# Selective scan, windowed attention, gated feed-forward and routed experts

A Trainium2 kernel in raw Bass, and a series of changes to it. Each change is traced through the code, then its result is given.

The kernel runs a selective state-space layer, windowed attention with a gated feed-forward part, and a routed expert layer over 8 sequences of 512 rows. Each engine walks the same list of units from `units(it)`, with the lanes "pre", "scan", "attn" and "finish" working on neighbouring sequences, while `EARLY_AT` adds the routing units and the 40 expert tiles to the first turns. For each of the 16 states, the scalar engine makes the decays `dA`, the gpsimd engine makes `dBu` and later `hc`, the vector engine scans, and the tensor engine sums the results into `y_bank`. Expert weights pass through a ring of five buffers, `wx`, loaded by the sync engine, with three PSUM banks for the matmuls. Order between engines comes from counted semaphores such as `s_h`, `s_dA`, `s_wx` and `s_myc`.

## The inputs

The reference program's inputs, by name, type and shape:

~~~text
L0_attn_hidden_states: float32 [8, 512, 128]
L0_attn_in_proj_w: float32 [512, 128]
L0_attn_conv_w: float32 [256, 1, 4]
L0_attn_conv_b: float32 [256]
L0_attn_x_proj_w: float32 [96, 256]
L0_attn_dt_proj_w: float32 [256, 64]
L0_attn_dt_proj_b: float32 [256]
L0_attn_dt_ln_w: float32 [64]
L0_attn_b_ln_w: float32 [16]
L0_attn_c_ln_w: float32 [16]
L0_attn_A_log: float32 [256, 16]
L0_attn_D: float32 [256]
L0_attn_out_proj_w: float32 [128, 256]
L0_ffn_gate_w: float32 [8, 128]
L0_ffn_gate_b: float32 [8]
L0_ffn_expert_bias: float32 [8]
L0_ffn_w1: float32 [8, 128, 512]
L0_ffn_b1: float32 [8, 512]
L0_ffn_w2: float32 [8, 512, 128]
L0_ffn_b2: float32 [8, 128]
L1_attn_Wq: float32 [128, 128]
L1_attn_bq: float32 [128]
L1_attn_Wk: float32 [128, 128]
L1_attn_bk: float32 [128]
L1_attn_Wv: float32 [128, 128]
L1_attn_bv: float32 [128]
L1_attn_Wo: float32 [128, 128]
L1_attn_bo: float32 [128]
L1_ffn_w_gate: int32 [384, 128]
L1_ffn_w_up: int32 [384, 128]
L1_ffn_w_down: int32 [128, 384]
~~~

## The kernel

This version passes the check below. Parts that the changes do not touch are left out, as marked.

~~~python
from contextlib import ExitStack
import numpy as np
import concourse.bass as bass
from concourse import mybir
F32 = mybir.dt.float32
BF16 = mybir.dt.bfloat16
I32 = mybir.dt.int32
U32 = mybir.dt.uint32
ALU = mybir.AluOpType
ACT = mybir.ActivationFunctionType
AX_X = mybir.AxisListType.X
P = 128
B, L, H = 8, 512, 128
NT = L // P
I, N, R, KC = 256, 16, 64, 4
NH = I // P
E, FF = 8, 512
FC = FF // P
HEADS, HD = 16, 8
WIN = 32
GQ = 32
G = L // GQ
KW = GQ + 2 * WIN
RG = 4
HID = 384
HC = HID // P
LN_EPS = 1e-5
RMS_EPS = 1e-6
NEG = -1e30
XW = R + 2 * N
TT = B * NT
MG = 4
NM = -(-(TT + E - 1) // MG) * MG
PACK = {}
# ... lines 35 to 43 left out
PACK_W = _at
ROUTE_SLOTS, ROUTE_TILES = 22, 25
RING = 4
MOE_BANKS = 3
WX_RING = 5
WX_B1, WX_W2, WX_B2 = FF, FF + FC, FF + FC + FC * H
WX = WX_B2 + H
CONSTS, FFN_CONSTS = 18, 20
MOE_AT = 4
SLOTS = 28
ATTN_AT = 10
FFN_AT = {12: 0, 16: 1, 20: 2}
PRE_AT = {0: ["xnT"], 1: ["hs0"], 2: ["hs1"], 3: ["conv0", "zg0"], 4: ["conv1", "sg0"], 5: ["conv2", "zg1"],
# ... lines 57 to 61 left out
FINISH_AT = {0: ["attnT"], 1: ["fin"], 2: ["finT0", "finT1"]}
# ... lines 63 to 98 left out
PLAN_AT = plan()
PLAN = [unit for units in PLAN_AT for unit in units]
LEAD = [("stats", 0), ("stats", 1), ("norm", 0), ("stats", 2), ("norm", 1)]
def early():
    at = {}
    def put(turn, slot, *units):
        at.setdefault((turn, slot), []).extend(units)
    for k in range(B):
        if k + 3 < B:
            put(-1, k, ("stats", k + 3))
        if k + 2 < B:
            put(-1, k, ("norm", k + 2))
        put(-1, k, ("xT", k))
        if k > 0:
            put(-1, k, ("gate", k - 1))
    put(-1, B, ("gate", B - 1))
    put(-1, B + 1, ("pick", 0))
    put(-1, B + 2, ("count", 0))
    put(-1, B + 3, ("place", 0))
    put(-1, 14, ("scatter", 0))
    put(0, MOE_AT, ("gather", 0), ("xt", 0))
    for m in range(NM + 2):
        slot = MOE_AT + m * (SLOTS - MOE_AT) // (NM + 2)
        if m >= 2:
            put(0, slot, ("add", m - 2))
        if m + 1 < NM:
            put(0, slot, ("xt", m + 1))
        if m < NM:
            put(0, slot, ("up", m))
        if 1 <= m <= NM:
            put(0, slot, ("down", m - 1))
    put(1, 0, ("clear", 0), ("rows", 0))
    return at
EARLY_AT = early()
# ... lines 133 to 153 left out
def program(nc, hidden, pack, wx_d, ffn_d, xn_d, xs_d, ys_d, bc_d, out):
    ctx = ExitStack()
    with ctx:
        def sb(name, shape, dt=F32):
            return ctx.enter_context(nc.sbuf_tensor(name, shape, dt))
        def bank(name):
            return ctx.enter_context(nc.psum_tensor(name, [P, 512], F32))
        def sem(name):
            return ctx.enter_context(nc.semaphore(name))
        pk = sb("pk", [P, PACK_W])
        def pc(name, rows=P):
            a, z = PACK[name]
            return pk[0:rows, a:z]
# ... lines 167 to 187 left out
        xnT = sb("xnT", [P, L])
        hs = sb("hs", [P, NH, L + KC])
        u = sb("u", [P, NH, L])
        xsq = sb("xsq", [P, NT, XW])
# ... lines 192 to 196 left out
        dtT = sb("dtT", [XW, L])
        bcr = [sb(f"bcr{k}", [P, 2, L]) for k in range(RING)]
        dc = sb("dc", [P, NH, L])
        z = [sb(f"z{k}", [P, NH, L]) for k in range(2)]
        th = sb("th", [P, NH, L])
        tg = sb("tg", [P, NH, L])
        dt = [sb(f"dt{k}", [P, NH, L])[:] for k in range(2)]
        dtu = [sb(f"dtu{k}", [P, NH, L])[:] for k in range(2)]
        sg = [sb(f"sg{k}", [P, NH, L])[:] for k in range(2)]
        drl_all = sb("drl", [P, NH, L])
        drl = drl_all[:]
        dab, de, dw, dln = z[0][:], z[1][:], th[:], tg[:]
        yg = dtu
        dBu = [sb(f"dBu{k}", [P, NH, L]) for k in range(2)]
        rbuf = sb("rbuf", [P, NH, L])
        hst = [sb(f"hst{k}", [P, NH, L]) for k in range(2)]
        hc = [sb(f"hc{k}", [P, NH, L]) for k in range(2)]
        logits = rbuf[:, 0, 0:TT * E].rearrange("p (t e) -> p t e", e=E)
        leq = rbuf[:, 0, TT * E:2 * TT * E].rearrange("p (t e) -> p t e", e=E)
        lcand = rbuf[:, 1, 0:TT * E].rearrange("p (t e) -> p t e", e=E)
        lmax = sb("lmax", [P, TT])
        onehot = sb("onehot", [P, TT, E], BF16)
        ones_t = sb("ones_t", [P, TT * E])
# ... lines 220 to 226 left out
        slot_b = sb("slot_b", [P, NT], U32)
        tile_f = sb("tile_f", [P, NM])
        tile_e = sb("tile_e", [P, NM], I32)
        outT = sb("outT", [P, L])
        x1r = sb("x1r", [P, NT, H])
# ... lines 232 to 263 left out
        tot, upto, slot_e = by_expert[0:3]
        tile_cmp = qT[:, 0:NM * E].rearrange("p (t e) -> p t e", e=E)
        q_flat = qbd[:].rearrange("p g h q -> p (g h q)")
        a_flat = attn_all[:].rearrange("p g r h d -> p (g r h d)")
        p_flat = pT_all[:].rearrange("p k q -> p (k q)")
        wx = [t[:, 0:WX] for t in (q_flat, a_flat, p_flat, k_flat, v_flat)]
        xg = [t[:, 3 * L:4 * L].rearrange("p (j d) -> p j d", d=H) for t in (q_flat, a_flat)]
        xgT = [p_flat[:, 3 * L + k * P:3 * L + (k + 1) * P] for k in range(MOE_BANKS)]
        h_T = [fh[:, k, :] for k in range(MOE_BANKS)]
        ys = [y_out[:], fsg[:].rearrange("p (j d) -> p j d", d=H)]
        work = [bank("work0"), bank("work1")]
        work1 = bank("work1_l1")
        dA = ctx.enter_context(nc.psum_tensor("dA", [P, NH, L], F32))
        y_bank = [bank("y_bank0"), bank("y_bank1")]
        more = bank("more")
        bank0 = work[0]
        bank1 = [work[1], work1, more]
        gates2d = more[:, 0:TT * E]
        gates_bank = gates2d.rearrange("p (t e) -> p t e", e=E)
        rank2d, tot_bank = y_bank[0][:, 0:TT * E], y_bank[1][:, 0:TT * E]
        rank_bank = rank2d
        moe_bank = bank1
        s_pack, s_ffn = sem("pack_in"), sem("ffn_in")
        s_const = sem("const_ready")
        s_constp = sem("constp_ready")
        s_expa = sem("expa_ready")
        s_xin, s_xres, s_out = sem("x_in_landed"), sem("x_res_landed"), sem("out_stored")
# ... lines 291 to 337 left out
        def seq(dram, b):
            if isinstance(b, int):
                return dram[b, :, :].rearrange("(j p) d -> p j d", p=P)
            return dram[bass.ds(b, 1), :, :].rearrange("o (j p) d -> p (o j) d", p=P)
        def tiles(dram, i):
            if isinstance(i, int):
                return dram[i, :, :, :].rearrange("j p d -> p j d")
            return dram[bass.ds(i, 1), :, :, :].rearrange("o j p d -> p (o j) d")
        def full0(eng, b, key):
            eng.wait_ge(s_full0, b * L0_N + L0_USES.index(key) + 1)
        def take0(eng, b, key):
            before(eng, s_free0, b * L0_N + L0_USES.index(key))
        def done0(eng, b, key):
            eng.wait_ge(s_free0, b * L0_N + L0_USES.index(key) + 1)
        def w1k(key):
            return bank1[L1_BANK[key]]
        def free1(key):
            return s_free1[L1_BANK[key]]
        def full1(eng, b, key):
            eng.wait_ge(s_full1, b * L1_N + L1_USES.index(key) + 1)
        def take1(eng, b, key):
            before(eng, free1(key), b * L1_PER[L1_BANK[key]] + L1_NO[key])
        def done1(eng, b, key):
            before(eng, free1(key), b * L1_PER[L1_BANK[key]] + L1_NO[key] + 1)
# ... lines 362 to 369 left out
        def before(eng, s, n):
            if isinstance(n, int) and n <= 0:
                return
            eng.wait_ge(s, n)
# ... lines 374 to 382 left out
        def units(it):
            for slot in range(SLOTS):
                for lane, name, k in PLAN_AT[slot]:
                    b = it + {"pre": 1, "scan": 0, "attn": -1, "finish": -2}[lane]
                    if name == "rows" and isinstance(b, int) and b == 0:
                        b = B
                    if not isinstance(b, int) or 0 <= b < B:
                        yield name, k, b
                if isinstance(it, int):
                    for name, k in EARLY_AT.get((it, slot), []):
                        yield name, k, 0
        @block.sync
        def _(sp):
            def x_load(k):
                sp.dma_start(xa[k % 4], seq(hidden, k)).then_inc(s_xa[k % 4], 16)
# ... lines 398 to 403 left out
            def weights(m):
                e = sp.value_load(tile_e[0:1, m:m + 1], min_val=0, max_val=E - 1)
                sp.dma_start(wx[m % WX_RING], wx_d[:, bass.ds(e, 1), :].rearrange("p o c -> p (o c)")).then_inc(
                    s_wx[m % WX_RING], 16)
            def early(name, k):
                if name == "norm":
                    sp.wait_ge(s_axn, (k + 1) * NT)
                    sp.dma_start(seq(xn_d, k), xna[k]).then_inc(s_xast[k], 16)
                    if k + 4 < B:
                        x_load(k + 4)
                    if k == 0:
                        sp.wait_ge(s_xast[0], 16)
                        sp.dma_start(x_in[:], seq(xn_d, 0)).then_inc(s_xin, 16)
                elif name == "scatter":
                    sp.wait_ge(s_route, ROUTE_TILES)
                    for m in range(3):
                        weights(m)
                elif name == "gather":
                    sp.wait_ge(s_scat, 16 * TT)
                    for k in range(B):
                        sp.wait_ge(s_xast[k], 16)
                    for r in range(2):
                        sp.dma_start(xg[r], tiles(xs_d, r)).then_inc(s_xg[r], 16)
                    for m in range(3, WX_RING):
                        weights(m)
                elif name == "xt":
                    r = k // MG
                    if k % MG == MG - 1 and r + 2 < NM // MG:
                        sp.wait_ge(s_xgT, k + 1)
                        sp.dma_start(xg[r % 2], tiles(xs_d, r + 2)).then_inc(s_xg[r % 2], 16)
                elif name == "add":
                    r = k // MG
                    if k + WX_RING < NM or k % MG == MG - 1:
                        sp.wait_ge(s_myc, k + 1)
                    if k + WX_RING < NM:
                        weights(k + WX_RING)
                    if k % MG == MG - 1:
                        sp.dma_start(tiles(ys_d, r), ys[r % 2]).then_inc(s_yst[r % 2], 16)
            def bc_rows(b, n):
                before(sp, s_hc, b * N + n - RING + 1)
                rows = bc_d[b:b + 1].rearrange("o (k n) t -> o n k t", k=2)
                sp.dma_start(bcr[n % RING][:], rows[:, n, :, :].to_broadcast([P, 2, L])).then_inc(s_bcr[n % RING], 16)
            def body(it, par):
                for name, k, b in units(it):
                    early(name, k)
# ... lines 449 to 474 left out
        def _(dve):
            v = nc.vector
            v.memset(minus_half[:], -0.5).then_inc(s_const, 1)
            v.memset(one[:], 1.0).then_inc(s_const, 1)
            v.memset(hs[:], 0.0).then_inc(s_const, 1)
            v.memset(xn1T[:], 0.0).then_inc(s_const, 1)
            v.memset(onesb[:], 1.0).then_inc(s_const, 1)
            v.memset(ones_t[:], 1.0).then_inc(s_const, 1)
            for k in range(2):
                v.memset(dA[:, k, :], 0.0).then_inc(s_const, 1)
            dve.wait_ge(s_const, 1)
            def stats_of(k):
                dve.wait_ge(s_xa[k % 4], k // 4 * 16 + 16)
                s = k % 2 * NT
                for j in range(NT):
                    v.bn_stats(stats[:, s + j, :], xa[k % 4][:, j, :]).then_inc(s_astat, 1)
                dve.wait_ge(s_astat, k * 9 + 4)
                before(dve, s_arstd, k - 1)
                v.memset(tick[:], 0.0)
                for j in range(NT):
                    v.bn_aggr(mv[:, s + j, :], stats[:, s + j, :]).then_inc(s_astat, 1)
                dve.wait_ge(s_astat, k * 9 + 8)
                v.tensor_scalar(var_e[:, s:s + NT], mv[:, s:s + NT, 1], LN_EPS, None, ALU.add).then_inc(s_astat, 1)
# ... lines 498 to 506 left out
            a = PACK["conv_w"][0]
            v.tensor_scalar(half_c[:], pk[:, a:a + NH * (KC + 1)], 0.5, None, ALU.mult).then_inc(s_const, 1)
            a = PACK["in_proj"][0]
            v.tensor_scalar(pk[:, a + I:a + 2 * I], pk[:, a + I:a + 2 * I], 0.5, None, ALU.mult).then_inc(s_const, 1)
            v.tensor_copy(identb[:], pc("ident")).then_inc(s_const, 1)
            v.tensor_copy(bandb[:], pc("band").rearrange("p (v k) -> p v k", v=3).unsqueeze(2)
                          .to_broadcast([P, 3, RG, KW])).then_inc(s_const, 1)
            v.tensor_copy(belowb[:], pc("below")).then_inc(s_const, 1)
            for h in range(NH):
                v.tensor_scalar(diag_d[:, h, :], pc("ident"), pc("d")[:, h:h + 1], None, ALU.mult).then_inc(s_const, 1)
            v.tensor_tensor(gate_row[:], pc("gate_b"), pc("expert_b"), ALU.add).then_inc(s_const, 1)
            v.tensor_scalar(bq_s[:], pc("bq"), float(HD) ** -0.5, None, ALU.mult).then_inc(s_const, 1)
            dve.wait_ge(s_expa, 1)
            v.tensor_scalar(neg_a[:], exp_a[:].rearrange("p (h n) -> p h n", h=NH), -1.0, None, ALU.mult).then_inc(s_const, 1)
            dve.wait_ge(s_ffn, 16)
            v.tensor_scalar(ffn[:], ffn_i, 1.0 / 127.0, None, ALU.mult).then_inc(s_const, 1)
            dve.wait_ge(s_const, FFN_CONSTS - 1)
            v.tensor_scalar(ffn[:, 0, :], ffn[:, 0, :], 0.5, None, ALU.mult).then_inc(s_const, 1)
            dve.wait_ge(s_const, FFN_CONSTS)
            route_no = [0]
            def routed(ins):
# ... lines 528 to 530 left out
            def pick():
                dve.wait_ge(s_agate, B)
                dve.wait_ge(s_zero, 16)
                routed(v.tensor_tensor(logits, gates_bank, gate_row[:].unsqueeze(1).to_broadcast([P, TT, E]), ALU.add))
                routed(v.tensor_reduce(lmax[:], logits, AX_X, ALU.max))
# ... lines 536 to 565 left out
            def early(name, k):
                if name == "stats":
                    stats_of(k)
                elif name == "norm":
                    norm_of(k)
                elif name == "pick":
                    pick()
                elif name == "place":
                    place()
                elif name == "add":
                    r, j = divmod(k, MG)
                    dve.wait_ge(s_mdn, k + 1)
                    if j == 0 and r >= 2:
                        dve.wait_ge(s_yst[r % 2], 16 * (r // 2))
                    v.tensor_tensor(ys[r % 2][:, j, :], moe_bank[k % MOE_BANKS][:, 0:H],
                                    wx[k % WX_RING][:, WX_B2:WX], ALU.add).then_inc(s_myc, 1)
                elif name == "clear":
                    dve.wait_ge(s_myc, NM)
                    v.memset(kT[:], 0.0).then_inc(s_clear, 1)
                    v.memset(vw, 1.0).then_inc(s_clear, 1)
            def step(n, b, par):
                dve.wait_ge(s_dBu, b * N + n + 1)
                dve.wait_ge(s_dA, (b * N + n + 1) * NH)
                before(dve, s_hc, b * N + n - 1)
                v.tensor_tensor_scan(hst[n % 2][:].rearrange("p h t -> p (h t)"),
                                     dA[:].rearrange("p h t -> p (h t)"),
                                     dBu[n % 2][:].rearrange("p h t -> p (h t)"), 0.0,
                                     ALU.mult, ALU.add).then_inc(s_h, 1)
            def conv(k, b):
                for h in range(NH):
                    src = hs[:, h, k:k + L]
                    w = half_c[:, h * KC + k:h * KC + k + 1]
                    if k == 0:
                        done0(dve, b, f"hs{h}")
                        before(dve, s_de, b)
                        v.tensor_scalar(z[0][:, h, :], src, w, half_c[:, NH * KC + h:NH * KC + h + 1],
                                        ALU.mult, ALU.add).then_inc(s_conv, 1)
                    else:
                        dve.wait_ge(s_conv, b * NH * KC + (k - 1) * NH + h + 1)
                        v.scalar_tensor_tensor(z[k % 2][:, h, :], src, w, z[(k - 1) % 2][:, h, :],
                                               ALU.mult, ALU.add).then_inc(s_conv, 1)
            def pre(name, b, par):
                if name.startswith("conv"):
                    conv(int(name[4:]), b)
                elif name in ("sg0", "sg1"):
                    h = int(name[2:])
                    dve.wait_ge(s_tg, b * NH + h + 1)
                    before(dve, s_yg, (b - 1) * NH)
                    v.scalar_tensor_tensor(sg[par][:, h, :], tg[:, h, :], 1.0, bank0[:],
                                           ALU.add, ALU.mult).then_inc(s_free0, 1)
                elif name == "u":
                    before(dve, s_ys, (b - 1) * (N + 1) + 1)
                    for h in range(NH):
                        dve.wait_ge(s_th, b * NH + h + 1)
                        v.scalar_tensor_tensor(u[:, h, :], th[:, h, :], 1.0, z[1][:, h, :],
                                               ALU.add, ALU.mult).then_inc(s_u, 1)
                elif name == "ss":
                    dve.wait_ge(s_xsq, b + 1)
                    for k, (a, w) in enumerate(((0, R), (R, N), (R + N, N))):
                        v.tensor_reduce(ss[:, :, k], xsq[:, :, a:a + w], AX_X, ALU.add).then_inc(s_ss, 1)
                    dve.wait_ge(s_ss, b * 5 + 3)
                    v.tensor_tensor(ms[:], ss[:], pc("rms_n").unsqueeze(1).to_broadcast([P, NT, 3]),
                                    ALU.mult).then_inc(s_ss, 1)
                    dve.wait_ge(s_ss, b * 5 + 4)
                    v.tensor_scalar(ms[:], ms[:], RMS_EPS, None, ALU.add).then_inc(s_ss, 1)
                elif name == "xdr":
                    dve.wait_ge(s_rr, b + 1)
                    before(dve, s_bc3, b)
                    xd = bank0[:, 0:NT * XW].rearrange("p (j c) -> p j c", c=XW)
                    for k, (a, w) in enumerate(((0, R), (R, N), (R + N, N))):
                        last = v.tensor_tensor(xdr[:, :, a:a + w], xd[:, :, a:a + w],
                                               rr[:, :, k:k + 1].to_broadcast([P, NT, w]), ALU.mult)
                        last.then_inc(s_free0 if k == 2 else s_xdr, 1)
                elif name in ("drl0", "drl1"):
                    h = int(name[3:])
                    dve.wait_ge(s_dab, b * NH + h + 1)
                    v.tensor_scalar(drl[:, h, :], bank0[:], pc("dt_b")[:, h:h + 1], 0.0,
                                    ALU.add, ALU.max).then_inc(s_free0, 1)
                elif name == "dw":
                    dve.wait_ge(s_de, b + 1)
                    v.tensor_scalar(dw, de, 1.0, None, ALU.add).then_inc(s_dw, 1)
                    dve.wait_ge(s_dw, b + 1)
                    v.scalar_tensor_tensor(dc[:], dw, -1.0, de, ALU.add, ALU.subtract).then_inc(s_dc, 1)
                elif name == "dt":
                    dve.wait_ge(s_dc, b * 2 + 1)
                    dve.wait_ge(s_dln, b + 1)
                    v.tensor_tensor(dc[:], dln, dc[:], ALU.subtract).then_inc(s_dc, 1)
                    dve.wait_ge(s_dc, b * 2 + 2)
                    done0(dve, b, "dtp1")
                    v.tensor_tensor(dt[par], dc[:], drl, ALU.add).then_inc(s_dt, 1)
                elif name == "dtu":
                    dve.wait_ge(s_dt, b + 1)
                    dve.wait_ge(s_u, b * NH + NH)
                    if not isinstance(b, int) or b >= 2:
                        full1(dve, b - 2, "out")
                    v.tensor_tensor(dtu[par], dt[par], u[:], ALU.mult).then_inc(s_dtu, 1)
            def layer1(name, k, b, par):
                if name == "y_end":
                    dve.wait_ge(s_ys, b * (N + 1) + N + 1)
                    for h in range(NH):
                        v.tensor_tensor(dtu[par][:, h, :], y_bank[h][:], sg[par][:, h, :], ALU.mult).then_inc(s_yg, 1)
                elif name in ("outT0", "outT1"):
                    c = int(name[4:])
# ... lines 669 to 716 left out
                elif name in ("finT0", "finT1"):
                    c = int(name[4:])
                    full1(dve, b, name)
                    v.tensor_tensor(y_out[:, 2 * c:2 * c + 2, :], x1r[:, 2 * c:2 * c + 2, :],
                                    w1k(name)[:, 0:2 * P].rearrange("p (j d) -> p j d", j=2),
                                    ALU.add).then_inc(free1(name), 1)
            def body(it, par):
                for name, k, b in units(it):
                    if isinstance(it, int):
# ... lines 726 to 728 left out
                    elif name == "rows":
                        before(dve, s_moe, b * 16 * NT)
                        v.tensor_tensor(slot_b[:], slot_f[:, 4 * b:4 * b + 4] if isinstance(b, int) else
                                        slot_f[:, bass.ds(b * 4, 4)],
                                        one[:].to_broadcast([P, NT]), ALU.mult).then_inc(s_slot, 1)
                    else:
                        pre(name, b, 1 - par)
# ... lines 736 to 738 left out
        def _(act):
            s = nc.scalar
            act.wait_ge(s_pack, 16)
            s.activation(exp_a[:], pc("a_log"), ACT.Exp).then_inc(s_expa, 1)
            act.wait_ge(s_const, CONSTS)
            def early(name, k):
                if name == "xT":
                    act.wait_ge(s_axT, k + 1)
                    before(act, s_agate, k - 1)
                    s.activation(xaT[k % 2], bank1[k % 2][:], ACT.Copy).then_inc(s_axTc, 1)
                elif name == "xt":
                    act.wait_ge(s_xgT, k + 1)
                    before(act, s_mh, k - MOE_BANKS + 1)
                    s.activation(xgT[k % MOE_BANKS], moe_bank[k % MOE_BANKS][:, 0:P], ACT.Copy).then_inc(s_xgTc, 1)
                elif name == "up":
                    act.wait_ge(s_mh, k + 1)
                    act.wait_ge(s_const, FFN_CONSTS)
                    before(act, s_mdn, k - MOE_BANKS + 1)
                    for c in range(FC):
                        q = slice(c * P, (c + 1) * P)
                        last = s.activation(h_T[k % MOE_BANKS][:, q], moe_bank[k % MOE_BANKS][:, q], ACT.Relu,
                                            bias=wx[k % WX_RING][:, WX_B1 + c:WX_B1 + c + 1])
                    last.then_inc(s_mr, 1)
            def decays(n, b, par):
                if n == 0:
                    act.wait_ge(s_dt, b + 1)
                before(act, s_h, b * N + n)
                for h in range(NH):
                    s.activation(dA[:, h, 1:L], dt[par][:, h, 1:L], ACT.Exp,
                                 scale=neg_a[:, h, n:n + 1]).then_inc(s_dA, 1)
            def pre(name, b, par):
                if name == "xnT":
                    full0(act, b, name)
                    s.copy(xnT[:], bank0[:]).then_inc(s_free0, 1)
                elif name in ("hs0", "hs1"):
                    h = int(name[2:])
                    full0(act, b, name)
                    before(act, s_conv, b * NH * KC)
                    s.copy(hs[:, h, 1:1 + L], bank0[:]).then_inc(s_free0, 1)
                elif name in ("zg0", "zg1"):
                    h = int(name[2:])
                    full0(act, b, name)
                    before(act, s_dc, 2 * b)
                    s.activation(tg[:, h, :], bank0[:], ACT.Tanh).then_inc(s_tg, 1)
                elif name == "conv3":
                    for h in range(NH):
                        act.wait_ge(s_conv, b * NH * KC + (KC - 1) * NH + h + 1)
                        s.activation(th[:, h, :], z[1][:, h, :], ACT.Tanh).then_inc(s_th, 1)
                elif name == "xdbl":
                    full0(act, b, name)
                    before(act, s_ss, b * 5)
                    s.activation(xsq[:], bank0[:, 0:NT * XW].rearrange("p (j c) -> p j c", c=XW),
                                 ACT.Square).then_inc(s_xsq, 1)
                elif name == "dtT":
                    full0(act, b, name)
                    before(act, s_bcd, b * 16)
                    s.copy(dtT[:], bank0[0:XW, :]).then_inc(s_free0, 1)
                elif name in ("dtp0", "dtp1"):
                    h = int(name[3:])
                    full0(act, b, name)
                    s.activation(dab[:, h, :], bank0[:], ACT.Abs, bias=pc("dt_b")[:, h:h + 1]).then_inc(s_dab, 1)
                elif name == "de":
                    act.wait_ge(s_dab, b * NH + NH)
                    act.wait_ge(s_u, b * NH + NH)
                    s.activation(de, dab, ACT.Exp, scale=-1.0).then_inc(s_de, 1)
                elif name == "dln":
                    act.wait_ge(s_dw, b + 1)
                    s.activation(dln, dw, ACT.Ln).then_inc(s_dln, 1)
                elif name == "start":
                    decays(0, b, par)
            def layer1(name, k, b):
                if name == "out":
                    full1(act, b, name)
# ... lines 812 to 837 left out
                elif name == "exp":
# ... lines 839 to 841 left out
                    for r in range(RG):
                        last = s.activation(pexp[k % 2][:, r, :], w1k(f"s{k}")[:, r * KW:(r + 1) * KW], ACT.Exp,
                                            bias=nmax[:, k, r:r + 1])
                    last.then_inc(free1(f"s{k}"), 1)
# ... lines 846 to 848 left out
                elif name == "ffn":
                    full1(act, b, f"gate{k}")
                    s.activation(fth[:], w1k(f"gate{k}")[:], ACT.Tanh).then_inc(s_fth, 1)
                elif name == "attnT":
                    full1(act, b, name)
                    s.activation(attnT[:], w1k(name)[:], ACT.Identity, bias=pc("bv")).then_inc(free1(name), 1)
                elif name == "fin":
                    full1(act, b, name)
                    s.activation(finT[:], w1k(name)[:], ACT.Identity, bias=pc("bo")).then_inc(free1(name), 1)
            def body(it, par):
                for name, k, b in units(it):
                    if isinstance(it, int):
                        early(name, k)
                    if name == "spread":
                        if k + 1 < N:
                            decays(k + 1, b, par)
                    else:
                        pre(name, b, 1 - par)
                        layer1(name, k, b)
            iterations(act, body)
        @block.gpsimd
        def _(pool):
            g_ = nc.gpsimd
            g_.memset(rbuf[:], 0.0).then_inc(s_constp, 1)
            def zero_slots():
                pool.wait_ge(s_constp, 1)
                pool.dma_start(xs_d.rearrange("i j p d -> (i j p d)").rearrange("(q r n) -> q r n", q=P, n=L),
                               rbuf[:, 0:1, :].to_broadcast([P, NM * H // L, L])).then_inc(s_zero, 16)
            pool.wait_ge(s_const, 1)
            def early(name, k):
                if name == "stats":
                    if k == 3:
                        zero_slots()
                    s = k % 2 * NT
                    pool.wait_ge(s_astat, k * 9 + 9)
                    before(pool, s_axn, (k - 1) * NT)
                    g_.tensor_tensor(rstd[:, s:s + NT], var_e[:, s:s + NT], minus_half[:, 0:NT],
                                     ALU.pow).then_inc(s_arstd, 1)
                elif name == "scatter":
                    pool.wait_ge(s_route, ROUTE_SLOTS)
                    for t in range(TT):
                        g_.indirect_dma_start(xs_d.rearrange("i j p d -> (i j p) d"),
                                              bass.IndirectOffsetOnAxis(ap=slot_u[:, t:t + 1], axis=0),
                                              xna[t // NT][:, t % NT, :], None).then_inc(s_scat, 16)
            for name, k in LEAD:
                early(name, k)
            pool.wait_ge(s_const, CONSTS)
            def rows(b):
                if isinstance(b, int) and b == 0:
                    for k in range(2):
                        pool.wait_ge(s_yst[k], 16 * NM // MG // 2)
                pool.wait_ge(s_xres, b * 16 + 16)
                pool.wait_ge(s_slot, b + 1)
                g_.tensor_tensor(tick_p[:], one[:], one[:], ALU.mult)
                for j in range(NT):
                    g_.indirect_dma_start(x_res[:, j, :], None, ys_d.rearrange("i j p d -> (i j p) d"),
                                          bass.IndirectOffsetOnAxis(ap=slot_b[:, j:j + 1], axis=0),
                                          compute_op=ALU.add).then_inc(s_moe, 16)
            def bc(b):
                done0(pool, b, "xdbl")
                if not isinstance(b, int) or b >= 1:
                    full0(pool, b - 1, "dtT")
                g_.tensor_tensor(xdn[:], xdr[:], pc("ln_row").unsqueeze(1).to_broadcast([P, NT, XW]),
                                 ALU.mult).then_inc(s_bc3, 1)
            def times_b(b, n, par):
                if n == 0:
                    pool.wait_ge(s_dtu, b + 1)
                pool.wait_ge(s_bcr[n % RING], (b * (N // RING) + n // RING) * 16 + 16)
                before(pool, s_h, b * N + n - 1)
                g_.tensor_tensor(dBu[n % 2][:], dtu[par], bcr[n % RING][:, 0:1, :].to_broadcast([P, NH, L]),
                                 ALU.mult).then_inc(s_dBu, 1)
            def times_c(b, n):
                pool.wait_ge(s_h, b * N + n + 1)
                pool.wait_ge(s_bcr[n % RING], (b * (N // RING) + n // RING) * 16 + 16)
                before(pool, s_ys, b * (N + 1) + n)
                g_.tensor_tensor(hc[n % 2][:], hst[n % 2][:], bcr[n % RING][:, 1:2, :].to_broadcast([P, NH, L]),
                                 ALU.mult).then_inc(s_hc, 1)
            def body(it, par):
                for name, k, b in units(it):
                    if isinstance(it, int):
                        early(name, k)
                    if name == "step":
                        if k + 1 < N:
                            times_b(b, k + 1, par)
                        times_c(b, k)
                    elif name == "start":
                        times_b(b, 0, 1 - par)
                    elif name == "rows":
                        rows(b)
                    elif name == "ss":
                        pool.wait_ge(s_ss, b * 5 + 5)
                        g_.tensor_tensor(rr[:].rearrange("p j k -> p (j k)"), ms[:].rearrange("p j k -> p (j k)"),
                                         minus_half[:, 0:NT * 3], ALU.pow).then_inc(s_rr, 1)
                    elif name == "bc":
                        bc(b)
                    elif name == "ln_a":
                        pool.wait_ge(s_stat1, b * 9 + 9)
                        g_.tensor_tensor(rstd1[:], var1[:], minus_half[:, 0:NT], ALU.pow).then_inc(s_rstd1, 1)
                    elif name == "q":
                        done1(pool, b, "q")
                        g_.tensor_tensor(qbd[:], qT[:].rearrange("p (g q) -> p g q", q=GQ).unsqueeze(2)
                                         .to_broadcast([P, G, RG, GQ]),
                                         pc("heads").unsqueeze(1).unsqueeze(3).to_broadcast([P, G, RG, GQ]),
                                         ALU.mult).then_inc(s_qbd, 1)
            iterations(pool, body)
        @block.tensor
        def _(pe):
            t = nc.tensor
            ident = pc("ident")
            pe.wait_ge(s_pack, 16)
            pe.wait_ge(s_const, CONSTS)
            def early(name, k):
                if name == "xT":
                    before(pe, s_axTc, k - 1)
                    for j in range(NT):
                        pe.wait_ge(s_axn, k * NT + j + 1)
                        last = t.transpose(bank1[k % 2][:, j * P:(j + 1) * P], xna[k][:, j, :], ident)
                    last.then_inc(s_axT, 1)
                elif name == "gate":
                    pe.wait_ge(s_axTc, k + 1)
                    for j in range(NT):
                        a = (k * NT + j) * E
                        last = t.matmul(gates2d[:, a:a + E], xaT[k % 2][:, j * P:(j + 1) * P], pc("gate_w"),
                                        start=True, stop=True)
                    last.then_inc(s_agate, 1)
                elif name == "count":
                    pe.wait_ge(s_route, 6)
                    oh = onehot[:].rearrange("p t e -> p (t e)")
                    t.matmul(rank2d, belowb[:], oh, start=True, stop=True)
                    t.matmul(tot_bank, onesb[:], oh, start=True, stop=True).then_inc(s_count, 1)
                elif name == "xt":
                    r, j = divmod(k, MG)
                    pe.wait_ge(s_xg[r % 2], 16 * (r // 2) + 16)
                    before(pe, s_myc, k - MOE_BANKS + 1)
                    t.transpose(moe_bank[k % MOE_BANKS][:, 0:P], xg[r % 2][:, j, :], ident).then_inc(s_xgT, 1)
                elif name == "up":
                    pe.wait_ge(s_xgTc, k + 1)
                    pe.wait_ge(s_wx[k % WX_RING], 16 * (k // WX_RING) + 16)
                    for c in range(FC):
                        q = slice(c * P, (c + 1) * P)
                        last = t.matmul(moe_bank[k % MOE_BANKS][:, q], wx[k % WX_RING][:, q], xgT[k % MOE_BANKS],
                                        start=True, stop=True)
                    last.then_inc(s_mh, 1)
                elif name == "down":
                    pe.wait_ge(s_mr, k + 1)
                    for c in range(FC):
                        q = slice(c * P, (c + 1) * P)
                        last = t.matmul(moe_bank[k % MOE_BANKS][:, 0:H], h_T[k % MOE_BANKS][:, q],
                                        wx[k % WX_RING][:, WX_W2 + c * H:WX_W2 + (c + 1) * H],
                                        start=(c == 0), stop=(c == FC - 1))
                    last.then_inc(s_mdn, 1)
            def sum_y(b, n):
                if n == 0:
                    if isinstance(b, int) and b == 0:
                        pe.wait_ge(s_route, ROUTE_SLOTS)
                    before(pe, s_yg, NH * b)
                    for h in range(NH):
                        last = t.matmul(y_bank[h][:], diag_d[:, h, :], u[:, h, :], start=True, stop=False)
                    last.then_inc(s_ys, 1)
                pe.wait_ge(s_hc, b * N + n + 1)
                for h in range(NH):
                    last = t.matmul(y_bank[h][:], ident, hc[n % 2][:, h, :], start=False, stop=(n == N - 1))
                last.then_inc(s_ys, 1)
            def pre(name, b, par):
                if name == "xnT":
                    take0(pe, b, name)
                    pe.wait_ge(s_xin, b * 16 + 16)
                    for j in range(NT):
                        last = t.transpose(bank0[:, j * P:(j + 1) * P], x_in[:, j, :], ident)
                    last.then_inc(s_full0, 1)
                elif name in ("hs0", "hs1", "zg0", "zg1"):
                    k = ("hs0", "hs1", "zg0", "zg1").index(name)
                    take0(pe, b, name)
                    t.matmul(bank0[:], pc("in_proj")[:, k * P:(k + 1) * P], xnT[:], start=True,
                             stop=True).then_inc(s_full0, 1)
                elif name == "xdbl":
                    take0(pe, b, name)
                    pe.wait_ge(s_u, b * NH + NH)
                    for j in range(NT):
                        for h in range(NH):
                            last = t.matmul(bank0[:, j * XW:(j + 1) * XW], u[:, h, j * P:(j + 1) * P],
                                            pc("x_proj")[:, h * XW:(h + 1) * XW], start=(h == 0), stop=(h == NH - 1))
                    last.then_inc(s_full0, 1)
                elif name == "dtT":
                    take0(pe, b, name)
                    pe.wait_ge(s_bc3, b + 1)
                    for j in range(NT):
                        last = t.transpose(bank0[0:XW, j * P:(j + 1) * P], xdn[:, j, :], ident)
                    last.then_inc(s_full0, 1)
                elif name in ("dtp0", "dtp1"):
                    h = int(name[3:])
                    take0(pe, b, name)
                    t.matmul(bank0[:], pc("dt_proj", R)[:, h * P:(h + 1) * P], dtT[0:R, :], start=True,
                             stop=True).then_inc(s_full0, 1)
            def layer1(name, k, b, par):
                if name == "y_end":
                    sum_y(b, N - 1)
                elif name == "out":
                    take1(pe, b, name)
                    if isinstance(b, int) and b == 0:
                        pe.wait_ge(s_myc, NM)
                    pe.wait_ge(s_yg, NH * b + NH)
                    for h in range(NH):
# ... lines 1052 to 1117 left out
                elif name == "fin":
# ... lines 1119 to 1122 left out
                    t.matmul(w1k(name)[:], pc("wo"), attnT[:], start=False, stop=True).then_inc(s_full1, 1)
            def body(it, par):
                for name, k, b in units(it):
                    if isinstance(it, int):
# ... lines 1127 to 1134 left out
def kernel(**inputs):
# ... lines 1136 to 1139 left out
    def cols(m):
        return np.concatenate([m[i:i + P].reshape(P, -1) for i in range(0, m.shape[0], P)], axis=1)
    def rows(m):
        return np.concatenate([m, np.zeros((P - m.shape[0], m.shape[1]), m.dtype)], axis=0)
    def spread(m):
        return np.broadcast_to(m.reshape(1, -1), (P, m.size))
    q, k = np.arange(P)[:, None] % GQ, np.arange(KW)[None, :]
# ... lines 1147 to 1177 left out
    args = [nc.dram_tensor(n, m.shape, mybir.dt.from_np(m.dtype), kind="ExternalInput").ap() for n, m in arrays.items()]
    out = nc.dram_tensor("out", (B, L, H), F32, kind="ExternalOutput").ap()
    xn_d = nc.dram_tensor("xn_d", (B, L, H), F32, kind="Internal").ap()
    xs_d = nc.dram_tensor("xs_d", (NM // MG, MG, P, H), F32, kind="Internal").ap()
    ys_d = nc.dram_tensor("ys_d", (NM // MG, MG, P, H), F32, kind="Internal").ap()
    bc_d = nc.dram_tensor("bc_d", (B, 2 * N, L), F32, kind="Internal").ap()
# ... lines 1184 to 1187 left out
~~~

## The check

Each version is built for the chip and then run in the instruction-level simulator with its race detector on. The run must end, and the outputs must be finite and agree with the reference within bounds. A version can fail by a data race (a PSUM bank conflict among them), a semaphore race, a deadlock, NaN or inf, wrong values, a read of memory that it has not written, or a refusal by the build. The simulator fills memory that was never written with NaN and refuses most reads of bytes that still belong to an earlier tile.

## Change 1, to the kernel above

~~~diff
--- before.py
+++ after.py
@@ -207,7 +207,7 @@
         drl = drl_all[:]
         dab, de, dw, dln = z[0][:], z[1][:], th[:], tg[:]
         yg = dtu
-        dBu = [sb(f"dBu{k}", [P, NH, L]) for k in range(2)]
+        dA = [sb(f"dA{k}", [P, NH, L]) for k in range(2)]
         rbuf = sb("rbuf", [P, NH, L])
         hst = [sb(f"hst{k}", [P, NH, L]) for k in range(2)]
         hc = [sb(f"hc{k}", [P, NH, L]) for k in range(2)]
@@ -273,7 +273,7 @@
         ys = [y_out[:], fsg[:].rearrange("p (j d) -> p j d", d=H)]
         work = [bank("work0"), bank("work1")]
         work1 = bank("work1_l1")
-        dA = ctx.enter_context(nc.psum_tensor("dA", [P, NH, L], F32))
+        dBu = ctx.enter_context(nc.psum_tensor("dBu", [P, NH, L], F32))
         y_bank = [bank("y_bank0"), bank("y_bank1")]
         more = bank("more")
         bank0 = work[0]
@@ -481,7 +481,7 @@
             v.memset(onesb[:], 1.0).then_inc(s_const, 1)
             v.memset(ones_t[:], 1.0).then_inc(s_const, 1)
             for k in range(2):
-                v.memset(dA[:, k, :], 0.0).then_inc(s_const, 1)
+                v.memset(dA[k][:], 0.0).then_inc(s_const, 1)
             dve.wait_ge(s_const, 1)
             def stats_of(k):
                 dve.wait_ge(s_xa[k % 4], k // 4 * 16 + 16)
@@ -580,16 +580,21 @@
                     v.tensor_tensor(ys[r % 2][:, j, :], moe_bank[k % MOE_BANKS][:, 0:H],
                                     wx[k % WX_RING][:, WX_B2:WX], ALU.add).then_inc(s_myc, 1)
                 elif name == "clear":
-                    dve.wait_ge(s_myc, NM)
                     v.memset(kT[:], 0.0).then_inc(s_clear, 1)
                     v.memset(vw, 1.0).then_inc(s_clear, 1)
             def step(n, b, par):
+                if n == 0:
+                    dve.wait_ge(s_dtu, b + 1)
+                dve.wait_ge(s_bcr[n % RING], (b * (N // RING) + n // RING) * 16 + 16)
+                before(dve, s_h, b * N + n)
+                v.tensor_tensor(dBu[:], dtu[par], bcr[n % RING][:, 0:1, :].to_broadcast([P, NH, L]),
+                                ALU.mult).then_inc(s_dBu, 1)
                 dve.wait_ge(s_dBu, b * N + n + 1)
                 dve.wait_ge(s_dA, (b * N + n + 1) * NH)
                 before(dve, s_hc, b * N + n - 1)
                 v.tensor_tensor_scan(hst[n % 2][:].rearrange("p h t -> p (h t)"),
-                                     dA[:].rearrange("p h t -> p (h t)"),
-                                     dBu[n % 2][:].rearrange("p h t -> p (h t)"), 0.0,
+                                     dA[n % 2][:].rearrange("p h t -> p (h t)"),
+                                     dBu[:].rearrange("p h t -> p (h t)"), 0.0,
                                      ALU.mult, ALU.add).then_inc(s_h, 1)
             def conv(k, b):
                 for h in range(NH):
@@ -762,9 +767,9 @@
             def decays(n, b, par):
                 if n == 0:
                     act.wait_ge(s_dt, b + 1)
-                before(act, s_h, b * N + n)
+                before(act, s_h, b * N + n - 1)
                 for h in range(NH):
-                    s.activation(dA[:, h, 1:L], dt[par][:, h, 1:L], ACT.Exp,
+                    s.activation(dA[n % 2][:, h, 1:L], dt[par][:, h, 1:L], ACT.Exp,
                                  scale=neg_a[:, h, n:n + 1]).then_inc(s_dA, 1)
             def pre(name, b, par):
                 if name == "xnT":
@@ -859,7 +864,7 @@
                 for name, k, b in units(it):
                     if isinstance(it, int):
                         early(name, k)
-                    if name == "spread":
+                    if name == "step":
                         if k + 1 < N:
                             decays(k + 1, b, par)
                     else:
@@ -910,13 +915,6 @@
                     full0(pool, b - 1, "dtT")
                 g_.tensor_tensor(xdn[:], xdr[:], pc("ln_row").unsqueeze(1).to_broadcast([P, NT, XW]),
                                  ALU.mult).then_inc(s_bc3, 1)
-            def times_b(b, n, par):
-                if n == 0:
-                    pool.wait_ge(s_dtu, b + 1)
-                pool.wait_ge(s_bcr[n % RING], (b * (N // RING) + n // RING) * 16 + 16)
-                before(pool, s_h, b * N + n - 1)
-                g_.tensor_tensor(dBu[n % 2][:], dtu[par], bcr[n % RING][:, 0:1, :].to_broadcast([P, NH, L]),
-                                 ALU.mult).then_inc(s_dBu, 1)
             def times_c(b, n):
                 pool.wait_ge(s_h, b * N + n + 1)
                 pool.wait_ge(s_bcr[n % RING], (b * (N // RING) + n // RING) * 16 + 16)
@@ -928,11 +926,7 @@
                     if isinstance(it, int):
                         early(name, k)
                     if name == "step":
-                        if k + 1 < N:
-                            times_b(b, k + 1, par)
                         times_c(b, k)
-                    elif name == "start":
-                        times_b(b, 0, 1 - par)
                     elif name == "rows":
                         rows(b)
                     elif name == "ss":
~~~

The change moves `dBu` to one PSUM tensor that `step` fills on the vector engine, makes `dA` two SBUF buffers, issues `decays` at "step", and drops the `s_myc` wait from "clear". Two things are to be checked: whether the "clear" memsets follow every read of `wx` data sharing those bytes, and whether each `dA[n % 2]` is overwritten only after scan n-2 has read it.

`early()` puts "add" 39 in turn 0 at slot 4 + 41 * 24 // 42 = 27, and "clear" in turn 1 at slot 0. "add" 39 waits for `s_mdn` at 40. "down" 39 in turn waits for `s_mr` at 40, behind the last Relu that takes its bias from `wx`, and "up" 39 waited for `s_wx[4]` at 128, the eighth load. So loads, tensor reads and scalar reads are over by then. The adds themselves are the remaining readers; "step" 0 of turn 1 stands between them and "clear" and waits for `s_dBu` as raised by its own multiply on the vector engine, whose queue the Trainium skill's page "PSUM — Partial Sum Buffer" calls strict FIFO, so that increment covers the earlier adds and both memsets come after them.

Let g be b * N + n; scan g raises `s_h` to g + 1. `before(act, s_h, b * N + n - 1)` therefore admits `decays` only after scan g - 2, and N = 16 is even, so that scan is the previous user of `dA[n % 2]`. States 0 and 1 follow the memsets counted in `CONSTS`, which also leave column 0 at zero. The single `dBu` is held by `before(dve, s_h, b * N + n)` until scan g - 1 has read it.

Verdict: it passes the check.

Result: the version passed the check.

## Change 2, on top of change 1

~~~diff
--- before.py
+++ after.py
@@ -875,15 +875,12 @@
         def _(pool):
             g_ = nc.gpsimd
             g_.memset(rbuf[:], 0.0).then_inc(s_constp, 1)
-            def zero_slots():
-                pool.wait_ge(s_constp, 1)
-                pool.dma_start(xs_d.rearrange("i j p d -> (i j p d)").rearrange("(q r n) -> q r n", q=P, n=L),
-                               rbuf[:, 0:1, :].to_broadcast([P, NM * H // L, L])).then_inc(s_zero, 16)
+            pool.wait_ge(s_constp, 1)
+            pool.dma_start(xs_d.rearrange("i j p d -> (i j p d)").rearrange("(q r n) -> q r n", q=P, n=L),
+                           rbuf[:, 0:1, :].to_broadcast([P, NM * H // L, L])).then_inc(s_zero, 16)
             pool.wait_ge(s_const, 1)
             def early(name, k):
                 if name == "stats":
-                    if k == 3:
-                        zero_slots()
                     s = k % 2 * NT
                     pool.wait_ge(s_astat, k * 9 + 9)
                     before(pool, s_axn, (k - 1) * NT)
~~~

The change removes `zero_slots` and issues its zero-fill DMA from `rbuf` to `xs_d` at the start of the gpsimd program instead of at the "stats" unit with k equal to 3. Two things are to be checked: whether the memset of `rbuf` completes before the DMA reads it, and whether the fill has landed before `pick` rewrites `rbuf` and the scatters write `xs_d`.

The gpsimd stream opens with `g_.memset(rbuf[:], 0.0).then_inc(s_constp, 1)`, then `pool.wait_ge(s_constp, 1)`, then the DMA. The increment sits on the memset itself, and the Trainium skill's "GPSIMD Engine Reference" counts such an instruction complete when the writes of all eight cores have drained into SBUF. The DMA therefore reads zeros on all 128 partitions. That wait is its only one and needs nothing from another engine, so the earlier place adds no dependence.

The fill covers 128 * 10 * 512 = 655360 elements, the size of `xs_d` at 10 * 4 * 128 * 128, and adds 16 to `s_zero`. `pick` holds `dve.wait_ge(s_zero, 16)` ahead of its write to `logits`, a view of `rbuf`. The skill's page "DMA: Bandwidth & Descriptors" says the full 16 means that all data has landed, so the source is free and the destination written. The scatters wait for `s_route` at `ROUTE_SLOTS`, 22, in the routing sequence that `pick` opens behind that wait. Their writes to `xs_d` come after the fill.

Verdict: it passes the check.

Result: the version passed the check.

## Change 3, on top of change 1

~~~diff
--- before.py
+++ after.py
@@ -977,10 +977,10 @@
                     t.transpose(moe_bank[k % MOE_BANKS][:, 0:P], xg[r % 2][:, j, :], ident).then_inc(s_xgT, 1)
                 elif name == "up":
                     pe.wait_ge(s_xgTc, k + 1)
-                    pe.wait_ge(s_wx[k % WX_RING], 16 * (k // WX_RING) + 16)
+                    pe.wait_ge(s_wx[k % MOE_BANKS], 16 * (k // MOE_BANKS) + 16)
                     for c in range(FC):
                         q = slice(c * P, (c + 1) * P)
-                        last = t.matmul(moe_bank[k % MOE_BANKS][:, q], wx[k % WX_RING][:, q], xgT[k % MOE_BANKS],
+                        last = t.matmul(moe_bank[k % MOE_BANKS][:, q], wx[k % MOE_BANKS][:, q], xgT[k % MOE_BANKS],
                                         start=True, stop=True)
                     last.then_inc(s_mh, 1)
                 elif name == "down":
@@ -988,7 +988,7 @@
                     for c in range(FC):
                         q = slice(c * P, (c + 1) * P)
                         last = t.matmul(moe_bank[k % MOE_BANKS][:, 0:H], h_T[k % MOE_BANKS][:, q],
-                                        wx[k % WX_RING][:, WX_W2 + c * H:WX_W2 + (c + 1) * H],
+                                        wx[k % MOE_BANKS][:, WX_W2 + c * H:WX_W2 + (c + 1) * H],
                                         start=(c == 0), stop=(c == FC - 1))
                     last.then_inc(s_mdn, 1)
             def sum_y(b, n):
~~~

The change makes the tensor engine's "up" and "down" units index `wx`, and "up" index and count `s_wx`, by `MOE_BANKS` instead of `WX_RING`. Two things are to be checked: whether `wx[k % MOE_BANKS]` holds tile k's expert weights when those matmuls read it, and whether `s_wx[k % MOE_BANKS]` reaches `16 * (k // MOE_BANKS) + 16` for every k.

`weights(m)` on the sync engine still loads `wx[m % WX_RING]`, with WX_RING = 5, while the matmuls now read `wx[k % MOE_BANKS]`, with MOE_BANKS = 3. For k = 0, 1 and 2 the indices agree. Tile 3 reads `wx[0]` after two loads, and that buffer then holds the weights loaded for tile 5. This is a fault of values, which would show when outputs are compared.

`s_wx[0]` is raised by loads 0, 5, 10 and so on, 16 each. "up" 3, 4 and 5 wait for 32 on semaphores 0, 1 and 2; loads 5, 6 and 7 supply this after adds 0, 1 and 2. "up" 6 waits for 16 * 2 + 16 = 48 on `s_wx[0]`, which needs load 10. The sync engine issues load 10 at "add" 5, after `s_myc` reaches 6. The vector engine's add 5 waits for `s_mdn` at 6, so for "down" 5. `early()` lists "up" m before "down" m - 1, so on the tensor engine "down" 5 stands behind "up" 6. `s_wx[0]` stays at 32 and the circle is closed before any output is compared.

Verdict: it deadlocks.

Result: the version deadlocked.

~~~text
DeadlockException: Deadlock detected!
simulate(): machine quiescent with 43 timeline(s) still parked — deadlock:
  core 0 I-1414: parked on SemWait { wait: SyncWait { sync_type: semaphore, id: 147, ant_name: Some("expert_y_full"), wait_mode: sem_ge_imm, wait_value: Some(6), wait_reg: None }, receive_overhead_ns: 7 }
  core 0 I-1416: parked on DeviceAcquire { device: Engine { engine: DVE, component: WAIT_STAGE }, role: OTHER, parts: DeviceParts { mask: 65535, mode: 0 } }
  core 0 I-1418: parked on DeviceAcquire { device: Engine { engine: DVE, component: WAIT_STAGE }, role: OTHER, parts: DeviceParts { mask: 65535, mode: 0 } }
  core 0 I-1420: parked on DeviceAcquire { device: Engine { engine: DVE, component: WAIT_STAGE }, role: OTHER, parts: DeviceParts { mask: 65535, mode: 0 } }
[cut]
~~~
